# A change to a kernel

A Trainium2 kernel in raw Bass. Each change is traced through the code before it is run; then its result is given, and at the end why.

## The inputs

The reference program's inputs, by name, type and shape:

~~~text
x: float32 [2, 1024, 256]
ctx_512: float32 [2, 77, 128]
g_xattn: float32 [2]
g_ffn: float32 [2]
L0_xattn_Wq: float32 [256, 256]
L0_xattn_bq: float32 [256]
L0_xattn_Wk: float32 [128, 256]
L0_xattn_bk: float32 [256]
L0_xattn_Wv: float32 [128, 256]
L0_xattn_bv: float32 [256]
L0_ffn_w1: float32 [256, 1024]
L0_ffn_b1: float32 [1024]
L0_ffn_w2: float32 [1024, 256]
L0_ffn_b2: float32 [256]
L1_xattn_Wq: float32 [256, 256]
L1_xattn_bq: float32 [256]
L1_xattn_Wk: float32 [128, 256]
L1_xattn_bk: float32 [256]
L1_xattn_Wv: float32 [128, 256]
L1_xattn_bv: float32 [256]
L1_xattn_Wo: float32 [256, 256]
L1_xattn_bo: float32 [256]
L1_ffn_wg: float32 [256, 8]
L1_ffn_w1: float32 [8, 256, 1024]
L1_ffn_b1: float32 [8, 1024]
L1_ffn_w2: float32 [8, 1024, 256]
L1_ffn_b2: float32 [8, 256]
~~~

## The kernel

This version passes the check below. Parts that the changes do not touch are left out, as marked.

~~~python
from contextlib import ExitStack
import concourse.bass as bass
from concourse import mybir
F32 = mybir.dt.float32
F32R = mybir.dt.float32r
BF16 = mybir.dt.bfloat16
I32 = mybir.dt.int32
U32 = mybir.dt.uint32
ALU = mybir.AluOpType
ACT = mybir.ActivationFunctionType
AX_X = mybir.AxisListType.X
P = 128
GRID8 = 1.5 * 2.0 ** 15
GRID2 = 1.5 * 2.0 ** 21
GRID0 = 1.5 * 2.0 ** 23
STEP = 0.25
# ... lines 17 to 22 stand in the diff
def flamingo_gated_two_layers(nc, x, ctx_512, g_xattn, g_ffn,
                              Wq0, bq0, Wk0, bk0, Wv0, bv0, w1_0, b1_0, w2_0, b2_0,
                              Wq1, bq1, Wk1, bk1, Wv1, bv1, Wo1, bo1, wg, w1, b1, w2, b2, out):
    B, S, D = x.shape
    KEYS, CD = ctx_512.shape[1:]
    FF = w1_0.shape[1]
    NE = wg.shape[1]
    TOK = B * S
    NT = TOK // P
    NC = NT // 4
    KD = D // P
    PAIRS = FF // (2 * P)
    HEADS, HD = 16, D // 16
    HH = HEADS // KD
    HK = HH * KEYS
    KJ = -(-HK // P)
    CAP = 2 * TOK // NE
    SLOT_TILES = NE * CAP // P
    KP = KEYS + 1
    NB_PAIRS = NC * PAIRS
# ... lines 43 to 47 left out
    normed_rows = nc.dram_tensor("normed_rows", [TOK, D], F32).ap()
    normed_tiles = normed_rows.rearrange("(t p) d -> p t d", p=P)
    with ExitStack() as ctx:
        def sb(name, shape, dt=F32):
            return ctx.enter_context(nc.sbuf_tensor(name, shape, dt))
        def sem(name):
            return ctx.enter_context(nc.semaphore(name))
        xr = sb("residual", [P, NT, D])
# ... lines 56 to 58 left out
        xn = sb("xn", [P, 2, 4, D])
# ... lines 60 to 63 left out
        tmp = sb("tmp", [P, 8192])
        kv = sb("kv", [P, 2 * 2 * HK])
        Vblk = sb("Vblk", [P, KJ, 4, P + HH])
# ... lines 67 to 70 left out
        wg_hi = sb("wg_hi", [P, KD, NE], F32R)
        wg_lo = sb("wg_lo", [P, KD, NE], F32R)
# ... lines 73 to 76 left out
        ident = sb("ident", [P, P])
# ... lines 78 to 81 left out
        tg = sb("tg", [P, 4])
        minus_half = sb("minus_half", [P, 4])
        st = sb("st", [P, 2, 4, 6])
# ... lines 85 to 87 left out
        slot_gate = sb("slot_gate", [P, SLOT_TILES])
        src_idx = sb("src_idx", [P, SLOT_TILES], I32)
        dst_idx = sb("dst_idx", [P, SLOT_TILES], I32)
        small = sb("small", [P, 64])
        PS = ctx.enter_context(nc.psum_tensor("PS", [P, 8, 512], F32))
        B1_0, B1, BK0, BQ0, BQ1, BK1 = 0, 8, 8 + 8 * NE, 10 + 8 * NE, 12 + 8 * NE, 14 + 8 * NE
        def view(a, *shape):
            n = 1
            for s in shape:
                n *= s
            v = tmp[:, a:a + n]
            names = " ".join(f"d{i}" for i in range(len(shape)))
            if len(shape) == 1:
                return v
            return v.rearrange(f"p ({names}) -> p {names}", **{f"d{i}": s for i, s in enumerate(shape)})
# ... lines 103 to 136 left out
        aB = view(0, 2, 2, 512)
        kB = view(2048, 2, 2, 512)
# ... lines 139 to 181 stand in the diff
        tD = view(4096, 4, D)
        T = PS[:, 0:2, :]
        H = PS[:, 2:6, :].rearrange("p (s f) n -> p s f n", s=2)
        O = PS[:, 6:8, :].rearrange("p b (t d) -> p (b t) d", d=D)
        SA = PS[:, 2, 0:4 * KP].rearrange("p (t n) -> p t n", t=4)
# ... lines 187 to 192 stand in the diff
        x_loaded = [sem(f"x_loaded{c}") for c in range(NC)]
        setup_loaded = sem("setup_loaded")
# ... lines 195 to 198 left out
        dve_chain = sem("dve_chain")
# ... lines 200 to 207 left out
        xn_ready = sem("xn_ready")
        xn_saved = [sem(f"xn_saved{s}") for s in range(2)]
        tr_ready = sem("tr_ready")
        xhi_ready = sem("xhi_ready")
        xlo_ready = sem("xlo_ready")
# ... lines 213 to 227 left out
        hT_used = sem("hT_used")
# ... lines 229 to 233 left out
        q_copied = sem("q_copied")
        c_scores = sem("c_scores")
        c_shift = sem("c_shift")
        c_exp = sem("c_exp")
# ... lines 238 to 240 left out
        c_copB = sem("c_copB")
        c_pv = sem("c_pv")
        c_conc = sem("c_conc")
        c_ctr = sem("c_ctr")
        c_ctcopied = sem("c_ctcopied")
        c_wo = sem("c_wo")
# ... lines 247 to 252 stand in the diff
        rt_rank = sem("rt_rank")
        rt_hot = sem("rt_hot")
        rt_slots = sem("rt_slots")
# ... lines 256 to 265 stand in the diff
            elif stage == 1:
                eng.wait_ge(x1_ready, 4 * (c + 1))
            elif stage == 2:
                eng.wait_ge(x2_ready, c + 1)
# ... lines 270 to 276 stand in the diff
                eng.wait_ge(hid_ready, PAIRS * (c + 1))
# ... lines 278 to 284 stand in the diff
        N_SETUP = 18
        @block.sync
        def _(sp):
            def load(dst, src):
                sp.dma_start(dst, src).then_inc(setup_loaded, 16)
            sp.dma_start(xr[:, 0:4, :], xf[:, 0:4, :]).then_inc(x_loaded[0], 16)
# ... lines 291 to 308 left out
            sp.dma_start(wo[:, :, :], Wo1.rearrange("(k p) e -> p k e", p=P)).then_inc(late_loaded, 16)
            sp.dma_start(b2_bc[:, :], b2_0.partition_broadcast(P)).then_inc(late_loaded, 16)
            sp.dma_start(bo_bc[:, :], bo1.partition_broadcast(P)).then_inc(late_loaded, 16)
            def load_unit(u):
                p = u % PAIRS
                a, b = (w1_0, w2_0) if u < PAIRS else (w1[u // PAIRS - 1], w2[u // PAIRS - 1])
                if u >= 2:
                    sp.wait_ge(w_hi_ready, u - 1)
                    sp.wait_ge(w_lo_ready, u - 1)
                dst = w_raw[:, u % 2, :, :, :]
                sp.dma_start(dst[:, 0, :, :],
                             a.rearrange("(k p) f -> p k f", p=P)[:, :, 256 * p:256 * p + 256]
                             ).then_inc(raw_loaded[u % 2], 16)
# ... lines 322 to 338 stand in the diff
        def _(pool):
            def link(ins, n=[0]):
                n[0] += 1
                ins.then_inc(pool_chain, 1)
                pool.wait_ge(pool_chain, n[0])
            pool.memset(minus_half[:, :], -0.5).then_inc(consts_made, 1)
            link(pool.memset(ident[:, :], 0.0))
            pool.affine_select(out=ident[:, :], in_=ident[:, :], compare_op=ALU.not_equal, fill=1.0,
                               base=0, pattern=[[-1, P]], channel_multiplier=1).then_inc(consts_made, 1)
            pool.memset(ones_row[:, :], 1.0).then_inc(consts_made, 1)
            link(pool.memset(headmask, 1.0))
            link(pool.affine_select(out=headmask, in_=headmask, compare_op=ALU.is_ge, fill=0.0,
                                    base=0, pattern=[[-HD, HH]], channel_multiplier=1))
            pool.affine_select(out=headmask, in_=headmask, compare_op=ALU.is_ge, fill=0.0,
                               base=HD - 1, pattern=[[HD, HH]], channel_multiplier=-1).then_inc(consts_made, 1)
            link(pool.memset(rowmask, 1.0))
            link(pool.affine_select(out=rowmask, in_=rowmask, compare_op=ALU.is_ge, fill=0.0,
                                    base=0, pattern=[[P, KJ], [-KEYS, HH]], channel_multiplier=1))
            pool.affine_select(out=rowmask, in_=rowmask, compare_op=ALU.is_ge, fill=0.0,
                               base=KEYS - 1, pattern=[[-P, KJ], [KEYS, HH]],
                               channel_multiplier=-1).then_inc(consts_made, 1)
            pool.memset(ones_bf[:, :], 1.0).then_inc(consts_made, 1)
            link(pool.memset(tri[:, :], 1.0))
            pool.affine_select(out=tri[:, :], in_=tri[:, :], compare_op=ALU.is_ge, fill=0.0,
                               base=-1, pattern=[[1, P]], channel_multiplier=-1).then_inc(consts_made, 1)
            pool.wait_ge(consts_made, 7)
            def power(r):
                pool.wait_ge(var_ready, r + 1)
                pool.tensor_tensor(rstd[:, r % 2, :], ve[:, r % 2, :], minus_half[:, :],
                                   ALU.pow).then_inc(rstd_ready, 1)
            def low_parts(u):
                pool.wait_ge(w_hi_ready, u + 1)
                pool.tensor_tensor(w_lo[:, u % RING, :, :, :].rearrange("p a b c -> p (a b c)"),
                                   w_raw[:, u % 2, :, :, :].rearrange("p a b c -> p (a b c)"),
                                   w_hi[:, u % RING, :, :, :].rearrange("p a b c -> p (a b c)").bitcast(F32),
                                   ALU.subtract).then_inc(w_lo_ready, 1)
# ... lines 375 to 378 left out
            for g in range(NB_PAIRS + 1):
                if g < NB_PAIRS:
                    pool.wait_ge(gelu_ready, 2 * (g + 1))
                    pool.tensor_tensor(g1B[:, g % 2, :, :], g0B[:, g % 2, :, :], g1B[:, g % 2, :, :],
                                       ALU.subtract).then_inc(slope_ready, 1)
                    if g % PAIRS == 1:
                        power(NC + g // PAIRS + 1)
                if g >= 1:
                    k = g - 1
                    pool.wait_ge(hhi_ready, k + 1)
                    if k >= 4:
# ... lines 390 to 414 stand in the diff
                    pool.indirect_dma_start(xn[:, e % 2, j, :], None, normed_rows,
                                            bass.IndirectOffsetOnAxis(ap=src_idx[:, a:a + 1].bitcast(U32), axis=0),
                                            bounds_check=TOK - 1, oob_is_err=False).then_inc(gathered[e % 2], 16)
# ... lines 418 to 437 left out
        def _(act):
            def link(ins, n=[0]):
                n[0] += 1
                ins.then_inc(act_chain, 1)
                act.wait_ge(act_chain, n[0])
            def x_hi(r):
                act.wait_ge(tr_ready, r + 1)
                if r >= 2:
                    round_used(act, r - 2)
                act.activation(xT_hi[:, r % 2, :, :], T, ACT.Copy).then_inc(xhi_ready, 1)
            def high_parts(u):
                act.wait_ge(raw_loaded[u % 2], 32 * (u // 2 + 1))
                if u >= RING:
                    v = u - RING
                    last = NB_PAIRS if v < PAIRS else NB_PAIRS + v - PAIRS + 1
                    act.wait_ge(hT_used, last)
                if u == RING - 1:
                    act.wait_ge(a_scores, NC)
                act.activation(w_hi[:, u % RING, :, :, :].rearrange("p a b c -> p (a b c)"),
                               w_raw[:, u % 2, :, :, :].rearrange("p a b c -> p (a b c)"),
                               ACT.Copy).then_inc(w_hi_ready, 1)
# ... lines 459 to 470 left out
            for g in range(NB_PAIRS + 1):
# ... lines 472 to 481 left out
                if g >= 1:
                    k = g - 1
                    act.wait_ge(quant_ready, k + 1)
                    if k >= 4:
                        act.wait_ge(hT_used, k - 3)
                    act.activation(hT_hi[:, k % 4, :, :], kB[:, k % 2, :, :], ACT.Copy).then_inc(hhi_ready, 1)
            for t in range(NT + 2):
                if t < NT and t % 4 == 0:
                    act.wait_ge(q_ready, t // 4 + 1)
                    for m in range(KD):
                        act.activation(qT[:, m, :], T[:, m, :], ACT.Identity,
                                       bias=biasT[:, BQ1 + m:BQ1 + m + 1]).then_inc(q_copied, 1)
# ... lines 494 to 525 stand in the diff
            for G in range(NE * PAIRS):
                e, p = divmod(G, PAIRS)
                act.wait_ge(hid_ready, NB_PAIRS + G + 1)
                if G >= 2:
                    act.wait_ge(hlo_ready, NB_PAIRS + G - 1)
# ... lines 531 to 540 left out
        def _(dve):
            def link(ins, n=[0]):
                n[0] += 1
# ... lines 544 to 554 stand in the diff
                link(ins)
                dve.tensor_scalar(ve[:, r % 2, :], mv[:, r % 2, :, 1], LN_EPS, None, ALU.add).then_inc(var_ready, 1)
            def apply(r):
# ... lines 558 to 567 stand in the diff
            def x_lo(r):
                dve.wait_ge(xhi_ready, r + 1)
                dve.tensor_tensor(xT_lo[:, r % 2, :, :], T, xT_hi[:, r % 2, :, :].bitcast(F32),
                                  ALU.subtract).then_inc(xlo_ready, 1)
# ... lines 572 to 696 left out
            def shift(t):
# ... lines 698 to 711 left out
            def normalise(s):
                dve.wait_ge(c_pv, s + 1)
                pv = PV.rearrange("p (m n) -> p m n", m=2)
                rc = recC[:, s % 2, :].rearrange("p (m h) -> p m h", m=2)
                if s >= 2:
                    dve.wait_ge(c_ctr, s - 1)
                link(dve.reciprocal(rc, pv[:, :, P:P + HH]))
                dve.tensor_tensor(conc[:, s % 2, :].rearrange("p (m h d) -> p m h d", m=2, h=HH),
                                  pv[:, :, 0:P].rearrange("p m (h d) -> p m h d", h=HH),
                                  bcast(rc.unsqueeze(3), [P, 2, HH, HD]), ALU.mult).then_inc(c_conc, 1)
            def heads_residual(s):
                dve.wait_ge(c_wo, s + 1)
                y = yC[:, s % 2, :]
                dve.tensor_tensor(y, AT1[:, 256:512], bo_bc[:, :], ALU.add).then_inc(c_wofree, 1)
# ... lines 726 to 789 stand in the diff
                                        notfirst.rearrange("p e s -> p (e s)"), tile_count, 0.0,
                                        ALU.mult, ALU.add))
            link(dve.tensor_tensor(posall.rearrange("p e k t -> p (e k t)"),
                                   incl.rearrange("p e k t -> p (e k t)"), tile_count, ALU.subtract))
# ... lines 794 to 799 left out
            link(dve.scalar_tensor_tensor(out=bl, in0=al, scalar=-float(P), in1=posk, op0=ALU.mult, op1=ALU.add))
            ixf2 = ixf.rearrange("p k t -> p (k t)")
            link(dve.scalar_tensor_tensor(out=al, in0=ixf2, scalar=float(CAP // P), in1=al,
# ... lines 803 to 830 stand in the diff
                dve.wait_ge(hT_used, k - 3)
                dve.tensor_copy(hT_hi[:, k % 4, :, :], gD[:, G % 2, :, :]).then_inc(hhi_ready, 1)
                dve.wait_ge(hhi_ready, k + 1)
                dve.tensor_tensor(hT_lo[:, k % 4, :, :], gD[:, G % 2, :, :],
                                  hT_hi[:, k % 4, :, :].bitcast(F32), ALU.subtract).then_inc(hlo_ready, 1)
            def low_parts(u):
                dve.wait_ge(w_hi_ready, u + 1)
                dve.tensor_tensor(w_lo[:, u % RING, :, :, :].rearrange("p a b c -> p (a b c)"),
                                  w_raw[:, u % 2, :, :, :].rearrange("p a b c -> p (a b c)"),
# ... lines 840 to 845 stand in the diff
                dve.wait_ge(o_free, NC + e + 1)
                if e >= 2:
# ... lines 848 to 864 left out
        def _(pe):
            def split_mm(o, lhs, rhs, start, stop, skip=False):
                (lh, ll), (rh, rl) = lhs, rhs
                pe.matmul(o, lh, rh, start=start, stop=False, skip_group_check=skip)
                pe.matmul(o, lh, rl, start=False, stop=False, skip_group_check=skip)
                return pe.matmul(o, ll, rh, start=False, stop=stop, skip_group_check=skip)
            def transpose_x(r):
                if r < 4 * NC:
                    pe.wait_ge(xn_ready, r + 1)
# ... lines 874 to 889 stand in the diff
            for b in range(2):
                pe.transpose(PS[:, 2, KEYS * b:KEYS * (b + 1)], ctx_sb[0:KEYS, b, :], ident[0:KEYS, 0:KEYS])
            pe.transpose(PS[:, 2, 256:256 + NBR], bias_rows[0:NBR, :], ident[0:NBR, 0:NBR])
# ... lines 893 to 952 left out
            def hidden(g):
                r = NC + g // PAIRS if g < NB_PAIRS else 4 * NC + (g - NB_PAIRS) // PAIRS
                u = unit_of(g)
                pe.wait_ge(xlo_ready, r + 1)
                pe.wait_ge(w_lo_ready, u + 1)
                if 2 <= g < NB_PAIRS:
# ... lines 959 to 964 stand in the diff
                    for k in range(KD):
                        w = [a[:, u % RING, 0, k, P * f:P * f + P] for a in (w_hi, w_lo)]
                        ins = split_mm(H[:, g % 2, f, :], w, xT(r, k), k == 0, k == KD - 1)
                ins.then_inc(hid_ready, 1)
            def project(g):
# ... lines 970 to 974 left out
                elif p == 0:
                    pe.wait_ge(x1_ready, NT)
# ... lines 977 to 983 left out
                ins.then_inc(hT_used, 1)
            for g in range(NB_PAIRS + LAG):
# ... lines 986 to 989 left out
                if g >= LAG:
# ... lines 991 to 1007 stand in the diff
                        pe.wait_ge(o_free, NC)
                    else:
                        pe.wait_ge(c_shift, t)
                    for m, a, z, bank, col in score_pieces():
# ... lines 1012 to 1019 stand in the diff
                    e = eC[:, s % 2, :, :].rearrange("p h k -> p (h k)")
                    def turn(jj, dst):
                        m, j = divmod(jj, KJ)
                        n = min(P, HK - j * P)
                        return pe.transpose(dst[0:n, :], e[:, m * HK + j * P:m * HK + j * P + n], ident[:, :])
                    pe.wait_ge(c_exp, s + 1)
# ... lines 1026 to 1039 left out
                    if s >= 1:
                        pe.wait_ge(c_conc, s)
                    pv = PV.rearrange("p (m n) -> p m n", m=2)
                    for q, jj in enumerate(ORDER):
                        if q == 4:
# ... lines 1045 to 1089 stand in the diff
            for G in range(NE * PAIRS + LAG):
                if G < NE * PAIRS:
                    hidden(NB_PAIRS + G)
# ... lines 1093 to 1116 left out
~~~

## The check

Each version is built for the chip and then run in the instruction-level simulator with its race detector on. The run must end, and the outputs must be finite and agree with the reference within bounds. A version can fail by a data race, a semaphore race, a deadlock, NaN or inf, wrong values, a read of memory that it has not written, or a refusal by the build. The simulator fills memory that was never written with NaN and refuses most reads of bytes that still belong to an earlier tile. The race detector takes semaphore waits and drains, with what follows from them, as order. Queue order serves between TensorE's matmuls and transposes, except in the row-tile case below; on another engine it does not order a compute instruction's write after an earlier compute instruction's read, whatever the distance. It also counts as data races, when nothing orders them, two engines on one PSUM bank and 32-partition quadrant, reads included; two matmuls from different row tiles of one tiling mode into one bank and quadrant; and two Pool instructions in which different Q7 cores both read or both write the same 16 partitions, the cores being counted from each operand's start partition. A wait on an engine's compute instruction covers its earlier compute instructions. Most reads of SBUF or PSUM bytes last written under another tensor's name are refused, padding included.

## Change 1, to the kernel above

~~~diff
--- before.py
+++ after.py
@@ -17,6 +17,8 @@
 LN_EPS = 1e-5
 GATE_EPS = 1e-9
 ORDER = [0, 1, 2, 3, 5, 6, 7, 8, 4, 9]
+ROUNDS = ([(0, c) for c in range(4)] + [(1, c) for c in range(4)]
+          + [(2, 0), (2, 1), (2, 2), (3, 0), (2, 3), (3, 1), (3, 2), (3, 3)])
 LAG = 3
 def bcast(ap, shape):
     return ap.to_broadcast(shape)
@@ -139,43 +141,52 @@
         g0B = view(4096, 2, 2, 512)
         g1B = view(6144, 2, 2, 512)
         eC = view(0, 2, HEADS, KEYS)
-        eT = view(2464, 2, 2 * KJ, P)
+        eT = view(2464, 2 * KJ, P)
         qT = view(5024, KD, 512)
         conc = view(6048, 2, D)
         concT = view(6560, 2, KD, P)
         yC = view(7072, 2, D)
         nmaxC = view(7584, 2, HEADS)
         recC = view(7616, 2, HEADS)
+        lgT = view(7648, 512)
         Kblk = kv[:, :].rearrange("p (a b n) -> p a b n", a=2, b=2)
-        onehotB = view(0, 32, P)
-        onehotA = view(4096, 32, 32)
-        sel = view(5120, 32, 2, 32)
-        r_at = [7168]
-        def small_take(n):
-            v = tmp[:, r_at[0]:r_at[0] + n]
+        r_at = [3744]
+        def small_take(*shape):
+            n = 1
+            for d in shape:
+                n *= d
+            v = view(r_at[0], *shape)
             r_at[0] += n
-            assert r_at[0] <= 8192
             return v
-        logits = small_take(NT * NE).rearrange("p (t e) -> p t e", t=NT)
-        top = small_take(NT * NE).rearrange("p (t e) -> p t e", t=NT)
-        topi = small_take(NT * NE).rearrange("p (t e) -> p t e", t=NT)
-        gval = small_take(32).rearrange("p (k t) -> p k t", k=2)
-        ixf = small_take(32).rearrange("p (k t) -> p k t", k=2)
+        logits = small_take(NT, NE)
+        top = small_take(NT, NE)
+        topi = small_take(NT, NE)
+        elog = small_take(NT, NE)
+        gval = small_take(2, NT)
+        ixf = small_take(2, NT)
+        scr_idx = small_take(2, 32)
+        notfirst = small_take(NE, 2 * NT)
         posk = small_take(32)
         al = small_take(32)
-        bl = small_take(32)
-        scr_idx = small_take(64).rearrange("p (a n) -> p a n", a=2)
+        bl = small_take(16).bitcast(BF16)
         iota_e = small_take(NE)
         iota_a = small_take(32)
-        iota_b = small_take(P)
-        idp1 = small_take(NT)
+        iota_b = small_take(P // 2).bitcast(BF16)
+        part1 = small_take(1)
+        tile_no = small_take(NT)
         sume = small_take(NT)
-        maskf = view(0, NE, 2, NT)
-        incl = view(256, NE, 2, NT)
-        notfirst = view(512, NE, 2 * NT)
-        posall = view(768, NE, 2, NT)
-        elog = view(1024, NT, NE)
-        mask_bf = ctx.enter_context(nc.sbuf_tensor("mask_bf", [P, NE, 2, NT], BF16))
+        mask_bf = small_take(NE * NT).bitcast(BF16).rearrange("p (e k t) -> p e k t", e=NE, k=2)
+        assert r_at[0] <= 5024
+        r_at[0] = 0
+        maskf = small_take(NE, 2, NT)
+        incl = small_take(NE, 2, NT)
+        posall = small_take(NE, 2, NT)
+        gleft = small_take(2, NT)
+        gate_bf = small_take(3 * NT).bitcast(BF16).rearrange("p (a k t) -> p a k t", a=3, k=2)
+        onehotB = view(5120, 2048).bitcast(BF16).rearrange("p (q n) -> p q n", q=32)
+        sel_tok = view(7168, 1024).bitcast(BF16).rearrange("p (q a n) -> p q a n", q=32, a=2)
+        sel_gate = view(2048, 1536).bitcast(BF16).rearrange("p (q a n) -> p q a n", q=32, a=3)
+        onehotA = view(1024, 32, 32)
         b2e_bc = kv[:, 0:NE * D].rearrange("p (e d) -> p e d", e=NE)
         gD = view(0, 2, 2, 512)
         yD = view(2048, 2, 4, D)
@@ -187,6 +198,7 @@
         ATA = PS[:, 3, :]
         SC = PS[:, 2:5, :]
         AT0, AT1, PV = PS[:, 5, :], PS[:, 6, :], PS[:, 7, 0:2 * (P + HH)]
+        LG = PS[:, 7, 512 - NT * NE:512].rearrange("p (t e) -> p t e", t=NT)
         def score_pieces():
             return [(0, 0, 6 * KEYS, 0, 0), (0, 6 * KEYS, HK, 1, 0),
                     (1, 0, 4 * KEYS, 1, 2 * KEYS), (1, 4 * KEYS, HK, 2, 0)]
@@ -247,6 +259,8 @@
         c_wofree = sem("c_wofree")
         x3_ready = sem("x3_ready")
         out_init = sem("out_init")
+        lgT_ready = sem("lgT_ready")
+        lgT_copied = sem("lgT_copied")
         lg_ready = sem("lg_ready")
         rt_in = sem("rt_in")
         rt_exp = sem("rt_exp")
@@ -256,10 +270,15 @@
         idx_ready = sem("idx_ready")
         b2e_loaded = sem("b2e_loaded")
         rt_consts = sem("rt_consts")
+        gates_read = sem("gates_read")
         gathered = [sem(f"gathered{s}") for s in range(2)]
         e_gelu = sem("e_gelu")
         y_ready = sem("y_ready")
         added = sem("added")
+        def round_of(stage, c):
+            return ROUNDS.index((stage, c))
+        def saves_before(r):
+            return sum(1 for q in range(r % 2, r, 2) if ROUNDS[q][0] == 3)
         def x_ready(eng, stage, c):
             if stage == 0:
                 eng.wait_ge(x_loaded[c], 16)
@@ -270,7 +289,7 @@
             else:
                 eng.wait_ge(x3_ready, 4 * (c + 1))
         def round_used(eng, r):
-            s, c = divmod(r, NC)
+            s, c = ROUNDS[r] if r < 4 * NC else (4, 0)
             if s == 0:
                 eng.wait_ge(a_scores, c + 1)
             elif s == 1:
@@ -278,7 +297,7 @@
             elif s == 2:
                 eng.wait_ge(q_ready, c + 1)
             elif s == 3:
-                eng.wait_ge(lg_ready, c + 1)
+                eng.wait_ge(lgT_ready, c + 1)
             else:
                 eng.wait_ge(hid_ready, NB_PAIRS + PAIRS * (r - 4 * NC + 1))
         block = ctx.enter_context(nc.Block())
@@ -322,17 +341,24 @@
                 sp.dma_start(dst[:, 1, :, :],
                              b[256 * p:256 * p + 256, :].rearrange("(f p) d -> p f d", p=P)
                              ).then_inc(raw_loaded[u % 2], 16)
-            for u in range(3 * PAIRS):
-                load_unit(u)
-            for c in range(NC):
+            def save(c):
                 sp.wait_ge(x3_ready, 4 * (c + 1))
                 sp.dma_start(out_tiles[:, 4 * c:4 * c + 4, :], xr[:, 4 * c:4 * c + 4, :]).then_inc(out_init, 16)
-                sp.wait_ge(xn_ready, 3 * NC + c + 1)
-                sp.dma_start(normed_tiles[:, 4 * c:4 * c + 4, :], xn[:, c % 2, :, :]).then_inc(xn_saved[c % 2], 16)
-                if c == NC - 1:
-                    sp.wait_ge(c_scores, NT)
-                    sp.dma_start(b2e_bc, b2.rearrange("e d -> (e d)").partition_broadcast(P)
-                                 .rearrange("p (e d) -> p e d", e=NE)).then_inc(b2e_loaded, 16)
+                r = round_of(3, c)
+                sp.wait_ge(xn_ready, r + 1)
+                sp.dma_start(normed_tiles[:, 4 * c:4 * c + 4, :], xn[:, r % 2, :, :]).then_inc(xn_saved[r % 2], 16)
+            for u in range(2 * PAIRS + 1):
+                load_unit(u)
+            save(0)
+            load_unit(2 * PAIRS + 1)
+            load_unit(2 * PAIRS + 2)
+            save(1)
+            load_unit(2 * PAIRS + 3)
+            save(2)
+            sp.wait_ge(c_scores, NT)
+            sp.dma_start(b2e_bc, b2.rearrange("e d -> (e d)").partition_broadcast(P)
+                         .rearrange("p (e d) -> p e d", e=NE)).then_inc(b2e_loaded, 16)
+            save(3)
             for u in range(3 * PAIRS, (NE + 1) * PAIRS):
                 load_unit(u)
         @block.gpsimd
@@ -390,25 +416,28 @@
                         pool.wait_ge(hT_used, k - 3)
                     pool.tensor_tensor(hT_lo[:, k % 4, :, :], kB[:, k % 2, :, :],
                                        hT_hi[:, k % 4, :, :].bitcast(F32), ALU.subtract).then_inc(hlo_ready, 1)
-            for c in range(NC):
-                low_parts(PAIRS + 2 * c)
-                power(2 * NC + c + 1)
-                low_parts(PAIRS + 2 * c + 1)
-            pool.wait_ge(x3_ready, 4 * NC)
+            pool.wait_ge(hT_used, NB_PAIRS)
             flag = dict(allow_small_or_imprecise_dtypes=True)
             pool.iota(iota_e, pattern=[[1, NE]], base=0, channel_multiplier=0, **flag).then_inc(rt_consts, 1)
             pool.iota(iota_a, pattern=[[1, 32]], base=0, channel_multiplier=0, **flag).then_inc(rt_consts, 1)
             pool.iota(iota_b, pattern=[[1, P]], base=0, channel_multiplier=0, **flag).then_inc(rt_consts, 1)
-            pool.iota(idp1, pattern=[[P, NT]], base=1, channel_multiplier=1, **flag).then_inc(rt_consts, 1)
+            pool.iota(part1, pattern=[[1, 1]], base=1, channel_multiplier=1, **flag).then_inc(rt_consts, 1)
+            pool.iota(tile_no, pattern=[[1, NT]], base=0, channel_multiplier=0, **flag).then_inc(rt_consts, 1)
             link(pool.memset(notfirst, 1.0))
             pool.memset(notfirst[:, :, 0:1], 0.0).then_inc(rt_consts, 1)
-            for c in range(1, NC):
-                power(3 * NC + c)
+            for c in range(NC):
+                if c + 1 < NC:
+                    power(round_of(2, c + 1))
+                low_parts(PAIRS + 2 * c)
+                if c >= 1:
+                    power(round_of(3, c - 1))
+                low_parts(PAIRS + 2 * c + 1)
+            power(round_of(3, NC - 1))
             def gather(e):
                 if e == 0:
                     pool.wait_ge(idx_ready, 1)
-                    for saved in xn_saved:
-                        pool.wait_ge(saved, 16 * (NC // 2))
+                    for q, saved in enumerate(xn_saved):
+                        pool.wait_ge(saved, 16 * saves_before(4 * NC + q))
                 pool.wait_ge(tr_ready, 4 * NC + e - 1)
                 for j in range(4):
                     a = 4 * e + j
@@ -494,32 +523,33 @@
                 if 1 <= t <= NT:
                     s = t - 1
                     act.wait_ge(c_trA, 2 * s + 1)
-                    if s >= 2:
-                        act.wait_ge(c_pv, s - 1)
-                    act.activation(eT[:, s % 2, 0:4, :], AT0.rearrange("p (j n) -> p j n", j=4),
+                    if s >= 1:
+                        act.wait_ge(c_pv, s)
+                    act.activation(eT[:, 0:4, :], AT0.rearrange("p (j n) -> p j n", j=4),
                                    ACT.Copy).then_inc(c_copA, 1)
                     act.wait_ge(c_trB, s + 1)
-                    act.activation(eT[:, s % 2, 4:8, :], AT1.rearrange("p (j n) -> p j n", j=4),
+                    act.activation(eT[:, 4:8, :], AT1.rearrange("p (j n) -> p j n", j=4),
                                    ACT.Copy).then_inc(c_copB, 1)
                     act.wait_ge(c_trA, 2 * s + 2)
                     n = HK - (KJ - 1) * P
-                    act.activation(eT[0:n, s % 2, 8:10, :], AT0[0:n, 0:2 * P].rearrange("p (j n) -> p j n", j=2),
+                    act.activation(eT[0:n, 8:10, :], AT0[0:n, 0:2 * P].rearrange("p (j n) -> p j n", j=2),
                                    ACT.Copy).then_inc(c_copA, 1)
-                if t < NT:
-                    act.wait_ge(c_shift, t + 1)
-                    act.activation(eC[:, t % 2, :, :], eC[:, t % 2, :, :], ACT.Exp, scale=HD ** -0.5
-                                   ).then_inc(c_exp, 1)
-                    if t % 4 == 2:
-                        x_hi(2 * NC + t // 4 + 1)
-                    if t % 2 == 1:
-                        high_parts(PAIRS + t // 2)
                 if t >= 2:
                     s = t - 2
                     act.wait_ge(c_ctr, s + 1)
                     act.activation(concT[:, s % 2, :, :], AT1[:, 0:256].rearrange("p (k n) -> p k n", k=2),
                                    ACT.Copy).then_inc(c_ctcopied, 1)
-            for c in range(1, NC):
-                x_hi(3 * NC + c)
+                if t < NT and t % 4 == 2 and t // 4 + 1 < NC:
+                    x_hi(round_of(2, t // 4 + 1))
+                if t < NT and t % 4 == 3 and t // 4 >= 1:
+                    x_hi(round_of(3, t // 4 - 1))
+                if t < NT:
+                    act.wait_ge(c_shift, t + 1)
+                    act.activation(eC[:, t % 2, :, :], eC[:, t % 2, :, :], ACT.Exp, scale=HD ** -0.5
+                                   ).then_inc(c_exp, 1)
+                    if t % 2 == 1:
+                        high_parts(PAIRS + t // 2)
+            x_hi(round_of(3, NC - 1))
             act.wait_ge(rt_in, 1)
             act.activation(elog, elog, ACT.Exp).then_inc(rt_exp, 1)
             x_hi(4 * NC)
@@ -544,11 +574,12 @@
                 ins.then_inc(dve_chain, 1)
                 dve.wait_ge(dve_chain, n[0])
             def stats(r):
-                x_ready(dve, r // NC, r % NC)
+                stage, c = ROUNDS[r]
+                x_ready(dve, stage, c)
                 if r >= 2:
                     dve.wait_ge(rstd_ready, r - 1)
                 for i in range(4):
-                    ins = dve.bn_stats(st[:, r % 2, i, :], xr[:, 4 * (r % NC) + i, :])
+                    ins = dve.bn_stats(st[:, r % 2, i, :], xr[:, 4 * c + i, :])
                 link(ins)
                 for i in range(4):
                     ins = dve.bn_aggr(mv[:, r % 2, i, :], st[:, r % 2, i, :])
@@ -558,10 +589,10 @@
                 dve.wait_ge(rstd_ready, r + 1)
                 if r >= 2:
                     dve.wait_ge(tr_ready, r - 1)
-                if r >= 3 * NC + 2:
-                    dve.wait_ge(xn_saved[r % 2], 16 * ((r - 3 * NC) // 2))
+                if saves_before(r):
+                    dve.wait_ge(xn_saved[r % 2], 16 * saves_before(r))
                 for i in range(4):
-                    ins = dve.tensor_scalar(xn[:, r % 2, i, :], xr[:, 4 * (r % NC) + i, :],
+                    ins = dve.tensor_scalar(xn[:, r % 2, i, :], xr[:, 4 * ROUNDS[r][1] + i, :],
                                             mv[:, r % 2, i, 0:1], rstd[:, r % 2, i:i + 1],
                                             ALU.subtract, ALU.mult)
                 ins.then_inc(xn_ready, 1)
@@ -726,64 +757,60 @@
                 dve.wait_ge(c_wofree, s + 1)
                 dve.scalar_tensor_tensor(out=xr[:, s, :], in0=y, scalar=tg[:, 1:2], in1=xr[:, s, :],
                                          op0=ALU.mult, op1=ALU.add).then_inc(x3_ready, 1)
-            for t in range(NT + 2):
-                if t < NT:
-                    r = 2 * NC + t // 4 + 1
-                    shift(t)
-                    if t % 4 == 0:
-                        stats(r)
-                    if t % 4 == 1:
-                        apply(r)
-                if 1 <= t <= NT:
-                    normalise(t - 1)
-                if t >= 2:
-                    heads_residual(t - 2)
-                if t < NT and t % 4 == 2:
-                    x_lo(r)
+            def copy_logits(c):
+                dve.wait_ge(lgT_ready, c + 1)
+                if c >= 1:
+                    dve.wait_ge(lg_ready, c)
+                dve.tensor_copy(lgT[0:NE, :], T[0:NE, 0, :]).then_inc(lgT_copied, 1)
             def top_two(c):
+                here = slice(4 * c, 4 * c + 4)
                 dve.wait_ge(lg_ready, c + 1)
-                link(dve.tensor_copy(logits[:, 4 * c:4 * c + 4, :], PS[:, 7 - c, 0:32]
-                                     .rearrange("p (t e) -> p t e", t=4)))
+                link(dve.tensor_copy(logits[:, here, :], LG[:, here, :]))
                 for t in range(4 * c, 4 * c + 4):
                     ins = dve.max(top[:, t, :], logits[:, t, :])
                 link(ins)
                 for t in range(4 * c, 4 * c + 4):
                     ins = dve.max_index(topi[:, t, :].bitcast(U32), top[:, t, :], logits[:, t, :])
                 link(ins)
-            for c in range(NC):
-                if c + 1 < NC:
-                    stats(3 * NC + c + 1)
-                    apply(3 * NC + c + 1)
-                top_two(c)
-                if c + 1 < NC:
-                    x_lo(3 * NC + c + 1)
-            dve.wait_ge(rt_consts, 5)
-            m1 = top[:, :, 0:1]
-            dve.tensor_tensor(elog, logits, bcast(m1, [P, NT, NE]), ALU.subtract).then_inc(rt_in, 1)
-            dve.wait_ge(rt_in, 1)
-            for k in range(2):
-                ins = dve.tensor_copy(ixf[:, k, :], topi[:, :, k].bitcast(U32))
-            link(ins)
-            for k in range(2):
-                ins = dve.tensor_tensor(mask_bf[:, :, k, :].rearrange("p e t -> p t e"),
-                                        bcast(ixf[:, k, :].unsqueeze(2), [P, NT, NE]),
-                                        bcast(iota_e.unsqueeze(1), [P, NT, NE]), ALU.is_equal)
-            ins.then_inc(rt_rank, 1)
-            dve.wait_ge(rt_rank, 1)
-            dve.wait_ge(rt_exp, 1)
-            link(dve.tensor_reduce(sume, elog, AX_X, ALU.add))
-            link(dve.reciprocal(sume, sume))
-            link(dve.tensor_tensor(elog, elog, bcast(sume.unsqueeze(2), [P, NT, NE]), ALU.mult))
-            for k in range(2):
-                m = mask_bf[:, :, k, :].rearrange("p e t -> p t e")
-                link(dve.tensor_tensor(maskf.rearrange("p e k t -> p k t e")[:, k, :, :], elog, m, ALU.mult))
-                link(dve.tensor_reduce(gval[:, k, :], maskf.rearrange("p e k t -> p k t e")[:, k, :, :],
-                                       AX_X, ALU.add))
-            link(dve.tensor_tensor(sume, gval[:, 0, :], gval[:, 1, :], ALU.add))
-            link(dve.tensor_scalar(sume, sume, GATE_EPS, None, ALU.max))
-            link(dve.reciprocal(sume, sume))
-            link(dve.tensor_tensor(gval, gval, bcast(sume.unsqueeze(1), [P, 2, NT]), ALU.mult))
-            link(dve.tensor_scalar(gval, gval, tg[:, 3:4], None, ALU.mult))
+                link(dve.tensor_copy(ixf[:, :, here], topi[:, here, 0:2].bitcast(U32).rearrange("p t k -> p k t")))
+                if c == 0:
+                    dve.wait_ge(rt_consts, 6)
+                for k in range(2):
+                    ins = dve.tensor_tensor(mask_bf[:, :, k, here].rearrange("p e t -> p t e"),
+                                            bcast(ixf[:, k, here].unsqueeze(2), [P, 4, NE]),
+                                            bcast(iota_e.unsqueeze(1), [P, 4, NE]), ALU.is_equal)
+                return ins
+            for t in range(NT + 2):
+                c = t // 4
+                if t < NT:
+                    shift(t)
+                    if t % 4 == 1 and c + 1 < NC:
+                        apply(round_of(2, c + 1))
+                    if t % 4 == 2 and c + 1 < NC:
+                        x_lo(round_of(2, c + 1))
+                    if t % 4 == 3 and c >= 1:
+                        x_lo(round_of(3, c - 1))
+                if t % 4 == 0 and c >= 2:
+                    copy_logits(c - 2)
+                if 1 <= t <= NT:
+                    normalise(t - 1)
+                if t >= 2:
+                    heads_residual(t - 2)
+                if t % 4 == 1 and c >= 1:
+                    stats(round_of(3, c - 1))
+                    if c >= 2:
+                        link(top_two(c - 2))
+                if t < NT:
+                    if t % 4 == 0 and c + 1 < NC:
+                        stats(round_of(2, c + 1))
+                    if t % 4 == 2 and c >= 1:
+                        apply(round_of(3, c - 1))
+            r = round_of(3, NC - 1)
+            apply(r)
+            x_lo(r)
+            copy_logits(NC - 1)
+            top_two(NC - 1).then_inc(rt_rank, 1)
+            dve.tensor_tensor(elog, logits, bcast(top[:, :, 0:1], [P, NT, NE]), ALU.subtract).then_inc(rt_in, 1)
             dve.wait_ge(rt_rank, 2)
             tile_count = PS[:, 5, 256:512]
             link(dve.tensor_tensor_scan(incl.rearrange("p e k t -> p (e k t)"),
@@ -803,28 +830,56 @@
                                           op0=ALU.mult, op1=ALU.add))
             link(dve.tensor_scalar(posk, posk, float(CAP), 1000.0, ALU.is_ge, ALU.mult))
             link(dve.tensor_tensor(al, al, posk, ALU.add))
+            dve.tensor_tensor(onehotB[:, 0:8, :], bcast(bl[:, 0:8].unsqueeze(2), [P, 8, P]),
+                              bcast(iota_b.unsqueeze(1), [P, 8, P]), ALU.is_equal).then_inc(rt_hot, 1)
             link(dve.tensor_tensor(onehotA, bcast(al.unsqueeze(2), [P, 32, 32]),
                                    bcast(iota_a.unsqueeze(1), [P, 32, 32]), ALU.is_equal))
+            dve.tensor_scalar(sel_tok[:, :, 0, :], onehotA, part1, None, ALU.mult)
             for k in range(2):
-                dve.tensor_tensor(sel[:, 16 * k:16 * k + 16, 0, :], onehotA[:, 16 * k:16 * k + 16, :],
-                                  bcast(idp1.unsqueeze(2), [P, NT, 32]), ALU.mult)
-                ins = dve.tensor_tensor(sel[:, 16 * k:16 * k + 16, 1, :], onehotA[:, 16 * k:16 * k + 16, :],
-                                        bcast(gval[:, k, :].unsqueeze(2), [P, NT, 32]), ALU.mult)
-            link(ins)
-            for q in range(4):
+                ins = dve.tensor_tensor(sel_tok[:, 16 * k:16 * k + 16, 1, :], onehotA[:, 16 * k:16 * k + 16, :],
+                                        bcast(tile_no.unsqueeze(2), [P, NT, 32]), ALU.mult)
+            ins.then_inc(rt_hot, 1)
+            for q in range(1, 4):
                 dve.tensor_tensor(onehotB[:, 8 * q:8 * q + 8, :],
                                   bcast(bl[:, 8 * q:8 * q + 8].unsqueeze(2), [P, 8, P]),
                                   bcast(iota_b.unsqueeze(1), [P, 8, P]), ALU.is_equal).then_inc(rt_hot, 1)
+            dve.wait_ge(rt_exp, 1)
+            link(dve.tensor_reduce(sume, elog, AX_X, ALU.add))
+            link(dve.reciprocal(sume, sume))
+            link(dve.tensor_tensor(elog, elog, bcast(sume.unsqueeze(2), [P, NT, NE]), ALU.mult))
             dve.wait_ge(rt_slots, 1)
-            tok1 = PS[:, 4, 0:32]
-            dve.tensor_copy(slot_gate[:, :], PS[:, 4, 32:64])
-            link(dve.tensor_scalar(scr_idx[:, 0, :], tok1, 1.0, -1.0, ALU.max, ALU.add))
-            link(dve.tensor_scalar(scr_idx[:, 1, :], tok1, 0.0, 2.0 * TOK, ALU.is_equal, ALU.mult))
-            dve.tensor_copy(src_idx[:, :], scr_idx[:, 0, :])
+            link(dve.tensor_copy(posk, PS[:, 4, 0:32]))
+            link(dve.scalar_tensor_tensor(out=posk, in0=PS[:, 4, 32:64], scalar=float(P), in1=posk,
+                                          op0=ALU.mult, op1=ALU.add))
+            link(dve.tensor_scalar(scr_idx[:, 0, :], posk, 1.0, -1.0, ALU.max, ALU.add))
+            dve.tensor_copy(src_idx[:, :], scr_idx[:, 0, :]).then_inc(idx_ready, 1)
+            link(dve.tensor_scalar(scr_idx[:, 1, :], posk, 0.0, 2.0 * TOK, ALU.is_equal, ALU.mult))
             dve.tensor_tensor(dst_idx[:, :], scr_idx[:, 0, :], scr_idx[:, 1, :], ALU.add).then_inc(idx_ready, 1)
-            dve.wait_ge(idx_ready, 1)
+            for k in range(2):
+                m = mask_bf[:, :, k, :].rearrange("p e t -> p t e")
+                link(dve.tensor_tensor(maskf.rearrange("p e k t -> p k t e")[:, k, :, :], elog, m, ALU.mult))
+                link(dve.tensor_reduce(gval[:, k, :], maskf.rearrange("p e k t -> p k t e")[:, k, :, :],
+                                       AX_X, ALU.add))
+            link(dve.tensor_tensor(sume, gval[:, 0, :], gval[:, 1, :], ALU.add))
+            link(dve.tensor_scalar(sume, sume, GATE_EPS, None, ALU.max))
+            link(dve.reciprocal(sume, sume))
+            link(dve.tensor_tensor(gval, gval, bcast(sume.unsqueeze(1), [P, 2, NT]), ALU.mult))
+            link(dve.tensor_scalar(gval, gval, tg[:, 3:4], None, ALU.mult))
+            link(dve.tensor_copy(gate_bf[:, 0, :, :], gval))
+            link(dve.tensor_tensor(gleft, gval, gate_bf[:, 0, :, :], ALU.subtract))
+            link(dve.tensor_copy(gate_bf[:, 1, :, :], gleft))
+            link(dve.tensor_tensor(gleft, gleft, gate_bf[:, 1, :, :], ALU.subtract))
+            link(dve.tensor_copy(gate_bf[:, 2, :, :], gleft))
+            for a in range(3):
+                ins = dve.tensor_tensor(sel_gate[:, :, a, :], onehotA,
+                                        bcast(gate_bf[:, a, :, :].rearrange("p k t -> p (k t)").unsqueeze(2),
+                                              [P, 32, 32]), ALU.mult)
+            ins.then_inc(rt_hot, 1)
+            dve.wait_ge(rt_slots, 2)
+            link(dve.tensor_copy(slot_gate[:, :], PS[:, 5, 64:96]))
+            link(dve.tensor_tensor(slot_gate[:, :], slot_gate[:, :], PS[:, 5, 32:64], ALU.add))
+            dve.tensor_tensor(slot_gate[:, :], slot_gate[:, :], PS[:, 5, 0:32], ALU.add).then_inc(gates_read, 1)
             x_lo(4 * NC)
-            dve.wait_ge(b2e_loaded, 16)
             def split_hidden(G):
                 k = NB_PAIRS + G
                 dve.wait_ge(e_gelu, 2 * (G + 1))
@@ -840,6 +895,8 @@
                                   w_hi[:, u % RING, :, :, :].rearrange("p a b c -> p (a b c)").bitcast(F32),
                                   ALU.subtract).then_inc(w_lo_ready, 1)
             def expert_out(e):
+                if e == 0:
+                    dve.wait_ge(b2e_loaded, 16)
                 dve.wait_ge(hT_used, NB_PAIRS + PAIRS * (e + 1))
                 dve.tensor_tensor(tD, O, bcast(b2e_bc[:, e, :].unsqueeze(1), [P, 4, D]),
                                   ALU.add).then_inc(o_free, 1)
@@ -874,16 +931,21 @@
                 else:
                     e = r - 4 * NC
                     pe.wait_ge(gathered[e % 2], 64 * (e // 2 + 1))
-                if r >= 1:
-                    pe.wait_ge(xlo_ready, r)
-                if r > 2 * NC and r < 4 * NC:
-                    pe.wait_ge(q_copied, KD * min(NC, r - 2 * NC))
+                T_free(r)
                 for i in range(4):
                     for k in range(KD):
                         ins = pe.transpose(T[:, k, P * i:P * i + P], xn[:, r % 2, i, P * k:P * k + P], ident[:, :])
                 ins.then_inc(tr_ready, 1)
             def xT(r, k, a=0, n=512):
                 return xT_hi[:, r % 2, k, a:a + n], xT_lo[:, r % 2, k, a:a + n]
+            queries, logit_chunks = [0], [0]
+            def T_free(r):
+                if r >= 1:
+                    pe.wait_ge(xlo_ready, r)
+                if queries[0]:
+                    pe.wait_ge(q_copied, KD * queries[0])
+                if logit_chunks[0]:
+                    pe.wait_ge(lgT_copied, logit_chunks[0])
             pe.wait_ge(consts_made, 3)
             transpose_x(0)
             pe.wait_ge(setup_loaded, 16 * N_SETUP)
@@ -959,6 +1021,8 @@
                     pe.wait_ge(pre_ready, 2 * (g - 1))
                 elif g == 0:
                     pe.wait_ge(val_copied, KJ)
+                elif g == NB_PAIRS + 1:
+                    pe.wait_ge(gates_read, 1)
                 elif g >= NB_PAIRS + 2:
                     pe.wait_ge(e_gelu, 2 * (g - NB_PAIRS - 1))
                 for f in range(2):
@@ -991,17 +1055,40 @@
                     project(g - LAG)
             pe.wait_ge(setup_sbuf, 9)
             pe.wait_ge(late_loaded, 48)
+            def logits_columns(c):
+                r = round_of(3, c)
+                pe.wait_ge(xlo_ready, r + 1)
+                T_free(0)
+                for k in range(KD):
+                    ins = split_mm(T[0:NE, 0, :], (wg_hi[:, k, :], wg_lo[:, k, :]), xT(r, k), k == 0, k == KD - 1)
+                ins.then_inc(lgT_ready, 1)
+                logit_chunks[0] += 1
+            def logits_rows(c):
+                pe.wait_ge(lgT_copied, c + 1)
+                for i in range(4):
+                    ins = pe.transpose(LG[:, 4 * c + i, :], lgT[0:NE, P * i:P * i + P], ident[0:NE, 0:NE])
+                ins.then_inc(lg_ready, 1)
+            def turn_heads(s):
+                pe.wait_ge(c_conc, s + 1)
+                pe.wait_ge(c_copB, min(s + 2, NT))
+                for k in range(KD):
+                    ins = pe.transpose(AT1[:, P * k:P * k + P], conc[:, s % 2, P * k:P * k + P], ident[:, :])
+                ins.then_inc(c_ctr, 1)
             for t in range(NT + 2):
+                c = t // 4
                 if t < NT:
-                    c = t // 4
                     b = c // (NC // 2)
                     if t % 4 == 0:
-                        pe.wait_ge(xlo_ready, 2 * NC + c + 1)
+                        pe.wait_ge(xlo_ready, round_of(2, c) + 1)
+                        if c >= 2:
+                            pe.wait_ge(xlo_ready, round_of(3, c - 2) + 1)
+                        T_free(0)
                         for m in range(KD):
                             for k in range(KD):
                                 w = [a[:, k, P * m:P * m + P] for a in (wq_hi, wq_lo)]
-                                ins = split_mm(T[:, m, :], w, xT(2 * NC + c, k), k == 0, k == KD - 1)
+                                ins = split_mm(T[:, m, :], w, xT(round_of(2, c), k), k == 0, k == KD - 1)
                         ins.then_inc(q_ready, 1)
+                        queries[0] += 1
                     pe.wait_ge(q_copied, KD * (c + 1))
                     if t == 0:
                         pe.wait_ge(pre_ready, 2 * NB_PAIRS)
@@ -1012,8 +1099,14 @@
                         ins = pe.matmul(SC[:, bank, col:col + z - a], qT[:, m, P * (t % 4):P * (t % 4) + P],
                                         Kblk[:, m, b, a:z], start=True, stop=True)
                     ins.then_inc(c_scores, 1)
-                    if t % 4 == 2:
-                        transpose_x(2 * NC + c + 1)
+                    if t % 4 == 2 and c + 1 < NC:
+                        transpose_x(round_of(2, c + 1))
+                    if t % 4 == 3 and c >= 1:
+                        transpose_x(round_of(3, c - 1))
+                if t % 4 == 0 and c >= 2:
+                    logits_columns(c - 2)
+                if t % 4 == 1 and c >= 2:
+                    logits_rows(c - 2)
                 if 1 <= t <= NT:
                     s = t - 1
                     b = s // (NT // 2)
@@ -1045,45 +1138,38 @@
                             pe.wait_ge(c_copB, s + 1)
                         if q == 8:
                             pe.wait_ge(c_copA, 2 * s + 2)
+                            if t >= 2:
+                                turn_heads(t - 2)
                         m, j = divmod(jj, KJ)
                         n = min(P, HK - j * P)
-                        ins = pe.matmul(pv[:, m, :], eT[0:n, s % 2, q, :], Vblk[0:n, j, 2 * b + m, :],
+                        ins = pe.matmul(pv[:, m, :], eT[0:n, q, :], Vblk[0:n, j, 2 * b + m, :],
                                         start=(q == 0), stop=(q == 2 * KJ - 1), skip_group_check=True)
                     ins.then_inc(c_pv, 1)
+                if t > NT:
+                    turn_heads(t - 2)
                 if t >= 2:
                     s = t - 2
-                    pe.wait_ge(c_conc, s + 1)
-                    pe.wait_ge(c_copB, min(s + 2, NT))
-                    if s >= 1:
-                        pe.wait_ge(c_wofree, s)
-                    for k in range(KD):
-                        ins = pe.transpose(AT1[:, P * k:P * k + P], conc[:, s % 2, P * k:P * k + P], ident[:, :])
-                    ins.then_inc(c_ctr, 1)
                     pe.wait_ge(c_ctcopied, s + 1)
                     for k in range(KD):
                         ins = pe.matmul(AT1[:, 256:512], concT[:, s % 2, k, :], wo[:, k, :],
                                         start=(k == 0), stop=(k == KD - 1))
                     ins.then_inc(c_wo, 1)
-            for c in range(NC):
-                if c + 1 < NC:
-                    transpose_x(3 * NC + c + 1)
-                pe.wait_ge(xlo_ready, 3 * NC + c + 1)
-                if c == 0:
-                    pe.wait_ge(c_conc, NT)
-                for i in range(4):
-                    o = PS[:, 7 - c, NE * i:NE * i + NE]
-                    for k in range(KD):
-                        ins = split_mm(o, xT(3 * NC + c, k, P * i, P), (wg_hi[:, k, :], wg_lo[:, k, :]),
-                                       k == 0, k == KD - 1)
-                ins.then_inc(lg_ready, 1)
+            transpose_x(round_of(3, NC - 1))
+            logits_columns(NC - 1)
+            logits_rows(NC - 1)
             pe.wait_ge(rt_rank, 1)
             pe.wait_ge(consts_made, 7)
             marks = mask_bf[:, :, :, :].rearrange("p e k t -> p (e k t)")
             pe.matmul(PS[:, 5, 0:256], tri[:, :], marks, start=True, stop=True)
             pe.matmul(PS[:, 5, 256:512], ones_bf[:, :], marks, start=True, stop=True).then_inc(rt_rank, 1)
             for q in range(32):
-                pe.wait_ge(rt_hot, q // 8 + 1)
-                ins = pe.matmul(PS[:, 4, 0:64], onehotB[:, q, :], sel[:, q, :, :].rearrange("p a n -> p (a n)"),
+                pe.wait_ge(rt_hot, q // 8 + 2)
+                ins = pe.matmul(PS[:, 4, 0:64], onehotB[:, q, :], sel_tok[:, q, :, :].rearrange("p a n -> p (a n)"),
+                                start=(q == 0), stop=(q == 31))
+            ins.then_inc(rt_slots, 1)
+            pe.wait_ge(rt_hot, 6)
+            for q in range(32):
+                ins = pe.matmul(PS[:, 5, 0:96], onehotB[:, q, :], sel_gate[:, q, :, :].rearrange("p a n -> p (a n)"),
                                 start=(q == 0), stop=(q == 31))
             ins.then_inc(rt_slots, 1)
             transpose_x(4 * NC)
~~~

### Trace

1. The hunks, in order.
 - ROUNDS lists 16 (stage, chunk) pairs.
 - The tmp views are re-cut: single-slot eT, new lgT, routing smalls from 3744, BF16 onehotB, sel_tok and sel_gate.
 - LG is a new PSUM view in bank 7, beside PV.
 - Semaphores lgT_ready, lgT_copied and gates_read are added; round_of, saves_before and round_used follow ROUNDS.
 - SP interleaves save(c) with load_unit.
 - Pool changes its iotas, its power order and the gather wait.
 - ACT uses one eT slot, moves the concT copy and reorders x_hi.
 - DVE gets copy_logits, top_two inside the loop and a split routing tail.
 - PE gets T_free, logits_columns, logits_rows and turn_heads, loses a `c_wofree` wait, and runs two slot matmul series.

2. Space in tmp. eT ends at 2464+1280=3744. The smalls add 512 (four of 128), 64, 64, 256, 80, 137 and 128, reaching 4985, under 5024. The second set ends at 848, under onehotA at 1024. onehotB is 5120..7168, sel_tok 7168..8192, sel_gate 2048..3584, and lgT 7648..8160. The BF16 counts are 4096=32*128, 2048=32*2*32 and 3072=32*3*32. All fit.

3. Do the new one-hot values survive BF16? part1 runs 1..128, tile_no 0..15, iota_b 0..127, all exact; the token is rebuilt as part1 plus 128 times tile. The gate is split into three BF16 parts and summed back. rt_hot counts onehotB first (1), sel_tok (2), three onehotB (5), sel_gate (6); PE waits `q // 8 + 2`, that is 2 to 5, then 6. The counts agree.

4. Are slot_gate and bank 5 safe for the experts? `hidden(NB_PAIRS+1)` writes banks 4 and 5 after `gates_read` 1. expert_out waits on hT_used, which follows that hidden, so slot_gate is complete before its use. Closed by `elif g == NB_PAIRS + 1`.

5. Round order. With NC=4, rounds 8 to 15 are (2,0),(2,1),(2,2),(3,0),(2,3),(3,1),(3,2),(3,3). PE transposes 9 at t=2, 10 at 6, 11 at 7, 12 at 10, 13 at 11, 14 at 15 and 15 at the end. DVE stats: 9 at t=0, 10 at 4, 11 at 5, 12 at 8, 13 at 9, 14 at 13, 15 at 17. Pool powers run 9, 10, 11, 12, 13, 14, 15. ACT's x_hi follows the same list. For apply(13), saves_before is 1; for apply(15) it is 2. No cycle shows here.

6. Could eT with one slot be overwritten early? ACT waits `c_pv, s` before writing eT for s, so every earlier PV matmul has read it. Closed.

7. LG lies in columns 384..511 of bank 7 and PV in 0..271, so the bytes are disjoint, but the bank and all four quadrants are shared. The Trainium skill's PSUM page says two engines on one bank and quadrant collide even at disjoint columns. The question is whether logits_rows can write while normalise reads PV.
 First trip: PE at t=8 issues PV for s=7 and increments c_pv to 8. DVE at t=8 runs shift(8), copy_logits(0), then normalise(7), which waits c_pv 8 and reads PV twice.
 PE at t=9 waits q_copied 6, then `pe.wait_ge(c_shift, t)`, value 9. That is shift(8), ahead of normalise(7). It issues the scores and then logits_rows(0), whose only wait is `lgT_copied, c + 1`, value 1. copy_logits(0) is also ahead of normalise(7).
 The latest c_conc wait on PE by then is turn_heads(6) at t=8, value 7, which is normalise(6). The c_ctcopied 7 wait covers an ACT copy of concT for s=6, and its chain reaches only normalise(6) as well.
 So nothing printed orders the transposes into LG after normalise(7)'s reads of bank 7. The later `c_conc, s` wait before PV stands after logits_rows. This stays open.

8. The same on the middle and last trips: logits_rows(1) at t=13 against normalise(11), where c_shift 13 and lgT_copied 2 both come ahead of it on DVE. logits_rows(2) at t=17 has no score matmul, and lgT_copied 3 comes from copy_logits(2), again ahead of normalise(15). logits_rows(3) comes after turn_heads(15), which waited c_conc 16, so that trip closes.

9. The removed lines `pe.wait_ge(c_wofree, s)` guarded AT1, bank 6. DVE's heads_residual(s-1) reads AT1[:, 256:512] while turn_heads(s) writes AT1[:, 0:256]. For t up to 16, turn_heads follows the AT1 transposes of the same trip, whose waits stand in lines left out, so those trips are not judged.
 At t=17 the path is printed in full: no `1 <= t <= NT` block runs, and turn_heads(15) waits c_conc 16 and c_copB 16. DVE's t=16 order is normalise(15), then heads_residual(14). c_conc 16 therefore says nothing about heads_residual(14), which starts only on c_wo 15 from the end of PE's t=16.
 PE goes from that matmul through logits_rows(2) to turn_heads(15), with no wait that covers the DVE read. This is a second unordered pair on one bank.

10. Remaining places. copy_logits reads T after lgT_ready, and T_free makes later writers of T wait on lgT_copied. lgT is rewritten only after lg_ready c. ACT's exp of elog is ordered by rt_in, and DVE reads elog after rt_exp. The Pool scatter's wait on dst_idx is in lines left out and is not judged.

11. Weighing: the unordered bank 7 pair at t=9 comes first, needs no unusual schedule, and every wait on its path is printed; the bank 6 pair at t=17 repeats the kind. A deadlock was not found and the arithmetic holds. The forecast is that the race detector reports a PSUM bank conflict between PE's writes to LG and DVE's reads of PV.

Verdict before the run: it fails with a data race (chance of passing: 5 in 100).

### Result

The version failed with a data race.

~~~text
PsumBankConflict: PSUM bank conflict (core 0): DVE READ(PS) and the earlier PE WRITE(PS) both use PSUM bank 7, partitions 0-31, and nothing orders them: the earlier instruction is PE instruction #1119 and engine DVE is only synchronized with PE instructions through #1109.
Prior Instruction I-4054 :  PE Matmult out=[dt.float32@PS_set+3992:[[4096, 128], [1, 8]]] in=[dt.float32@ident_set:[[128, 8], [1, 8]], dt.float32@tmp_set+8032:[[8192, 8], [1, 128]]] start_tensor_calc=True stop_tensor_calc=True is_transpose=True tile_size=(32, 128) tile_position=(0, 0)  update:S[lg_ready]++1
Current Instruction I-2021 : DVE Reciprocal wait:S[c_ctr]>=6 out=[dt.float32@tmp_set+7632:[[8192, 128], [1, 16]]] in=[dt.float32@PS_set+3712:[[4096, 128], [136, 2], [1, 8]]]  update:S[dve_chain]++1
~~~

## Trying a fix

Step 7's pair: PS+3992 is LG column 24, logits_rows(0)'s last transpose; `c_ctr>=6` marks normalise(7)'s Reciprocal. A repair supplies c_conc before logits_rows. Steps 8 and 9 repeat it. Unlisted mirror: top_two(0) reads LG after normalise(8); trip 10's PV waits only for normalise(8).

~~~diff
--- before.py
+++ after.py
@@ -262,4 +262,5 @@
         lgT_ready = sem("lgT_ready")
         lgT_copied = sem("lgT_copied")
+        lg_used = sem("lg_used")
         lg_ready = sem("lg_ready")
         rt_in = sem("rt_in")
@@ -766,5 +767,6 @@
                 here = slice(4 * c, 4 * c + 4)
                 dve.wait_ge(lg_ready, c + 1)
-                link(dve.tensor_copy(logits[:, here, :], LG[:, here, :]))
+                dve.tensor_copy(logits[:, here, :], LG[:, here, :]).then_inc(lg_used, 1)
+                dve.wait_ge(lg_used, c + 1)
                 for t in range(4 * c, 4 * c + 4):
                     ins = dve.max(top[:, t, :], logits[:, t, :])
@@ -1066,4 +1068,5 @@
             def logits_rows(c):
                 pe.wait_ge(lgT_copied, c + 1)
+                pe.wait_ge(c_conc, min(4 * c + 8, NT))
                 for i in range(4):
                     ins = pe.transpose(LG[:, 4 * c + i, :], lgT[0:NE, P * i:P * i + P], ident[0:NE, 0:NE])
@@ -1072,4 +1075,6 @@
                 pe.wait_ge(c_conc, s + 1)
                 pe.wait_ge(c_copB, min(s + 2, NT))
+                if s >= 1:
+                    pe.wait_ge(c_wofree, s)
                 for k in range(KD):
                     ins = pe.transpose(AT1[:, P * k:P * k + P], conc[:, s % 2, P * k:P * k + P], ident[:, :])
@@ -1133,4 +1138,6 @@
                     if s >= 1:
                         pe.wait_ge(c_conc, s)
+                    if t >= 10:
+                        pe.wait_ge(lg_used, (t - 6) // 4)
                     pv = PV.rearrange("p (m n) -> p m n", m=2)
                     for q, jj in enumerate(ORDER):
~~~

logits_rows waits for c_conc 8, 12, 16 and 16, so every earlier PV read is done. A new semaphore on the LG copy holds PV at trips 10 and 14 for counts 1 and 2; each copy belongs to the DVE trip before, so no cycle arises. The restored c_wofree wait closes bank 6 at trip 17. The main risk is a later fault in the routing tail or in left-out lines. Chance of passing: 82 in 100.

The patched version passed the check.

The run confirms that the patched version is ordered as the check asks; it was not run on a chip. The patch cures the reported pair and keeps the change, but `logits_rows` now holds the trip's later `eC` transposes behind `normalise`. "trip 10's PV waits only for normalise(8)" is a guess past lines left out. No run tested the `lg_used` or `c_wofree` hunk alone, so neither is proven to be needed.

## Why change 1 failed

The rule comes from the check and the PSUM page: two engines with nothing to order them on one bank and 32-partition quadrant conflict, even at disjoint columns. The earlier kernel also put the first chunk's logits in bank 7, but only after `pe.wait_ge(c_conc, NT)`, which covered the last `PV` read.

A chip would be exposed too: the Trainium skill's PSUM page says such accesses, if they coincide, raise `PSUM_COLLISION` and can return wrong data.

The trace in hindsight. The forecast was right, and for the reported cause. Step 7 decided it, and its waits recount correctly. Step 8's later trips follow by the same reading, but no run reported them. Step 9's pair at t=17 was not reported either; the patched version adds `pe.wait_ge(c_wofree, s)` in `turn_heads`, so it lacks that pair, which fits the step but does not prove it. The trace looked at bank 7 in one direction: it did not ask whether `top_two` has read `LG` before the next trip's PV matmuls write the bank. Steps 9 and 10 left the earlier AT1 trips and the Pool scatter unjudged because lines are left out; the passing run reports no race there. Its `turn_heads` has the `c_wofree` wait back for every `s` from 1 on, so it does not show whether left-out waits alone would order the AT1 trips, nor which wait serves the scatter.

To carry over. When a change moves a PSUM result into spare columns of a bank whose quadrants another engine still uses, check for order, direct or through other waits, that covers that engine's last access before the new write, and not merely earlier work on its queue; then check the new result's own read against the bank's next write. When it deletes or moves a block, list the waits that protected the old placement, here `c_conc, NT` and `c_wofree`.
